# A change to a kernel

A Trainium2 kernel in Tile for eight cores. Each change is traced through the code before it is run; then its result is given, and at the end why.

## The inputs

From the reference program:

~~~python
kernel_name = 'mk_conv_seq_d1_conv_nchw512_364b45'
_drawn_inputs = setup_float32
def setup_float32(seed: int = 0):
    np.random.seed(seed)
    _w = jnp.asarray
    def _rec_inputs():
        import jax
        import jax.numpy as jnp
        _gk = jax.random.key(0)
        x = 7.22e-05 + 1 * jax.random.normal(jax.random.fold_in(_gk, 1), (16, 512, 32, 32), jnp.float32)
        return x
    x = _rec_inputs()
    def _L0_conv_setup():
        import jax, jax.numpy as jnp
        import numpy as np
        NUM_GROUPS = 32
        EPS = 1e-06
        def group_norm(x, gamma, beta):
            B, C, H, W = x.shape
            xg = x.reshape(B, NUM_GROUPS, C // NUM_GROUPS, H, W)
            mean = jnp.mean(xg, axis=(2, 3, 4), keepdims=True)
            var = jnp.var(xg, axis=(2, 3, 4), keepdims=True)
            xn = ((xg - mean) * jax.lax.rsqrt(var + EPS)).reshape(B, C, H, W)
            return xn * gamma[None, :, None, None] + beta[None, :, None, None]
        def conv1x1(x, w, b):
            return jnp.einsum('oc,bchw->bohw', w, x) + b[None, :, None, None]
        key = jax.random.key(0)
        ks = jax.random.split(key, 10)
        B, C, H, W = (16, 512, 32, 32)
        s = 1.0 / np.sqrt(C)
        inp = {'hidden_states': jax.random.normal(ks[0], (B, C, H, W), dtype=jnp.float32), 'norm_gamma': jnp.ones((C,), dtype=jnp.float32), 'norm_beta': jnp.zeros((C,), dtype=jnp.float32), 'wq': jax.random.normal(ks[1], (C, C), dtype=jnp.float32) * s, 'bq': jnp.zeros((C,), dtype=jnp.float32), 'wk': jax.random.normal(ks[2], (C, C), dtype=jnp.float32) * s, 'bk': jnp.zeros((C,), dtype=jnp.float32), 'wv': jax.random.normal(ks[3], (C, C), dtype=jnp.float32) * s, 'bv': jnp.zeros((C,), dtype=jnp.float32), 'wo': jax.random.normal(ks[4], (C, C), dtype=jnp.float32) * s, 'bo': jnp.zeros((C,), dtype=jnp.float32)}
        return inp
    _L0_conv_all = _L0_conv_setup()
    _L0_conv_in = {k: v for k, v in _L0_conv_all.items() if k in ('norm_gamma', 'norm_beta', 'wq', 'bq', 'wk', 'bk', 'wv', 'bv', 'wo', 'bo', )}
    del _L0_conv_all
    return {
        "x": x,
        "L0_conv_norm_gamma": _L0_conv_in["norm_gamma"],
        "L0_conv_norm_beta": _L0_conv_in["norm_beta"],
        "L0_conv_wq": _L0_conv_in["wq"],
        "L0_conv_bq": _L0_conv_in["bq"],
        "L0_conv_wk": _L0_conv_in["wk"],
        "L0_conv_bk": _L0_conv_in["bk"],
        "L0_conv_wv": _L0_conv_in["wv"],
        "L0_conv_bv": _L0_conv_in["bv"],
        "L0_conv_wo": _L0_conv_in["wo"],
        "L0_conv_bo": _L0_conv_in["bo"],
    }
def setup_float32(seed=0):
    import zlib
    import numpy as np
    out = dict(_drawn_inputs(seed))
    spreads = {'L0_conv_norm_gamma': (1.0, 0.2),
     'L0_conv_norm_beta': (0.0, 0.1),
     'L0_conv_bq': (0.0, 0.8),
     'L0_conv_bk': (0.0, 0.8),
     'L0_conv_bv': (0.0, 0.1),
     'L0_conv_bo': (0.0, 0.1)}
    factors = {}
    for name, (base, spread) in spreads.items():
        noise = np.random.default_rng([zlib.crc32(name.encode()), seed]).standard_normal(out[name].shape)
        drawn = base * np.exp(spread * noise) if base else spread * noise
        out[name] = jnp.asarray(drawn.astype(out[name].dtype))
    for name, factor in factors.items():
        out[name] = (out[name] * factor).astype(out[name].dtype)
    return out
def setup_inputs():
    return {k: jnp.asarray(v).astype(jnp.bfloat16) for k, v in setup_float32(0).items()}
~~~

## The kernel

This version passes the check below.

~~~python
from contextlib import ExitStack
import concourse.bass as bass
from concourse import mybir
from concourse.libnrt import PhysicalAddress, logical_to_physical_core_id, get_dma_mask_from_physical
from concourse.masks import make_identity
F32, BF16 = mybir.dt.float32, mybir.dt.bfloat16
ACT = mybir.ActivationFunctionType
ALU = mybir.AluOpType
AX = mybir.AxisListType
ET = mybir.EngineType
C, N, P = 512, 1024, 128
CT, JT = C // P, N // P
EPS = 1e-6
SWQ = ((0, 1), (0, 3), (1, 2), (2, 0), (3, 1))
SCALE = float(C) ** -0.5
def input_shard_spec():
    return {"x": (("core_a", "core_b", "hbm"), None, None, None)}
def arm_info(arm):
    base = arm.logical - arm.logical % 8
    phys = [logical_to_physical_core_id(base + r, arm.node_id_4) for r in range(8)]
    return arm.logical % 8, phys, PhysicalAddress.from_phys(phys[0], node_id=arm.node_id_4)
def popc(m):
    return bin(m).count("1")
def kernel(tc, ins, outs):
    nc = tc.nc
    x, out = ins["x"], outs[0]
    w = {k: ins["L0_conv_" + k] for k in ("norm_gamma", "norm_beta", "wq", "bq", "wk", "bk", "wv", "bv", "wo", "bo")}
    pid = nc.sync.partition_id()
    is0 = pid == 0
    o5 = out.rearrange("(r b) (t p) h w -> b t p r (h w)", b=2, p=P)
    with ExitStack() as st:
        const = st.enter_context(tc.tile_pool(name="const", bufs=1))
        big = st.enter_context(tc.tile_pool(name="big", bufs=1))
        small = st.enter_context(tc.tile_pool(name="small", bufs=3))
        pp = st.enter_context(tc.tile_pool(name="pp", bufs=4))
        otp = st.enter_context(tc.tile_pool(name="otp", bufs=4))
        psS = st.enter_context(tc.tile_pool(name="psS", bufs=3, space=bass.MemoryType.PSUM))
        psA = st.enter_context(tc.tile_pool(name="psA", bufs=2, space=bass.MemoryType.PSUM))
        xs = [const.tile([P, CT, N], BF16, name=f"x{b}") for b in range(2)]
        wqk = big.tile([P, 2, CT, C], BF16, name="wqk", tag="Pt", bufs=2)
        wvo = big.tile([P, 2, CT, C], BF16, name="wvo", tag="Pt", bufs=2)
        wos = otp.tile([64, C], BF16, name="wos", tag="ot")
        wall = const.tile([P, 8, CT, 64], BF16, name="wall")
        recs = [const.tile([P, CT, 7, 512], BF16, name=f"rec{i}") for i in range(3)]
        rech = const.tile([P, 2, CT, 7, 256], BF16, name="rech")
        cc = st.enter_context(tc.collective(replica_groups=[list(range(8))], shared_outs=[wall[:], rech[:]] + [r_[:] for r_ in recs], sems=17))
        st.enter_context(tc.manual_schedule(engines={ET.PE, ET.DVE, ET.Activation, ET.SP}))
        semi = iter(cc.sems)
        zt = const.tile([P, 256], BF16, name="zt")
        nc.vector.memset(zt[:], 0.0)
        def load_x(b, ts=range(CT)):
            for t in ts:
                nc.sync.dma_start(out=xs[b][:, t, :], in_=x[b, t * P:(t + 1) * P].rearrange("p h w -> p (h w)"))
        def wview(k, lo, n):
            return w[k].rearrange("(t p) c -> p t c", p=P)[:, lo:lo + n, :]
        load_x(0)
        for t in range(CT):
            for i, k in enumerate(("wq", "wk")):
                nc.sync.dma_start(out=wqk[:, i, t:t + 1, :], in_=wview(k, t, 1))
        vrow = const.tile([4 * CT, P], BF16, name="vrow")
        for n_, k in enumerate(("bq", "norm_gamma", "norm_beta", "bo")):
            nc.gpsimd.dma_start(out=vrow[n_ * CT:(n_ + 1) * CT, :], in_=w[k].rearrange("(t p) -> t p", p=P))
        bvb = otp.tile([P, C], BF16, name="bvb", tag="ot")
        nc.sync.dma_start(out=wos[:], in_=w["wo"][bass.ds(pid * 64, 64), :])
        nc.sync.dma_start(out=wvo[:, 0], in_=wview("wv", 0, 4))
        load_x(1)
        nc.sync.dma_start(out=wvo[:, 1], in_=wview("wo", 0, 4))
        nc.sync.dma_start(out=bvb[:], in_=w["bv"].rearrange("(o c) -> o c", o=1).to_broadcast([P, C]))
        ident = const.tile([P, P], BF16, name="ident")
        make_identity(nc, ident[:])
        grp = const.tile([P, P], F32, name="grp")
        nc.gpsimd.memset(grp[:], 1.0 / 16.0)
        g3 = grp[:].rearrange("p (g s) -> p g s", s=16)
        nc.gpsimd.affine_select(out=g3, in_=g3, pattern=[[-16, 8], [0, 16]], compare_op=ALU.is_ge, fill=0.0, base=0, channel_multiplier=1)
        nc.gpsimd.affine_select(out=g3, in_=g3, pattern=[[16, 8], [0, 16]], compare_op=ALU.is_ge, fill=0.0, base=15, channel_multiplier=-1)
        grph = const.tile([P, P], F32, name="grph")
        nc.gpsimd.tensor_scalar(out=grph[:], in0=grp[:], scalar1=0.5, scalar2=None, op0=ALU.mult)
        mhalf = const.tile([P, CT], F32, name="mhalf")
        nc.gpsimd.memset(mhalf[:], -0.5)
        def spin(n):
            warm = psA.tile([P, 256], F32, name="warm", tag="ps")
            for _ in range(n):
                nc.tensor.matmul(warm[:], lhsT=zt[:, :P], rhs=zt[:], start=True, stop=True)
        mt = [psS.tile([P, n, 512], F32, name=f"M{n}", tag="S") for n in (1, 1, 2)]
        mps = [mt[0][:, 0], mt[1][:, 0], mt[2][:, 0], mt[2][:, 1]]
        def do_M(ks):
            for k in ks:
                for m in range(CT):
                    nc.tensor.matmul(mps[m], lhsT=wqk[:, 0, k, m * P:(m + 1) * P], rhs=wqk[:, 1, k, :], start=(k == 0), stop=(k == CT - 1))
        vec = const.tile([P, 4, CT], BF16, name="vec")
        wtmp = otp.tile([P, 2, CT, 64], BF16, name="wtmp", tag="ot")
        wosT, wmine = wtmp[:, 0], wtmp[:, 1]
        hs = big.tile([P, CT, N], BF16, name="h")
        gab = [None, None]
        def gn_stats(b):
            st2 = small.tile([P, CT + 1, 2], F32, name=f"st2{b}", bufs=1)
            for t in range(CT):
                halves = 1 if b == 0 and t == 3 else 2
                if b == 0 and t in (1, 3):
                    n, d = (N, 1) if t == 1 else (512, 4)
                    i = xs[b][:, t, N - n:]
                    nc.scalar.activation(out=hs[:, 0, :n], in_=i, func=ACT.Copy, scale=1.0 / n, accum_out=st2[:, d, 0:1])
                    nc.scalar.activation(out=hs[:, 1, :n], in_=i, func=ACT.Square, scale=float(n) ** -0.5, accum_out=st2[:, d, 1:2])
                    if t == 1:
                        continue
                bs = small.tile([P, 2, 6], F32, name="bs")
                for h_ in range(halves):
                    nc.vector.bn_stats(out=bs[:, h_, :], in_=xs[b][:, t, h_ * 512:(h_ + 1) * 512])
                nc.vector.bn_aggr(out=st2[:, t, :], in_=bs[:, :halves])
                nc.vector.scalar_tensor_tensor(out=st2[:, t, 1:2], in0=st2[:, t, 0:1], scalar=st2[:, t, 0:1], in1=st2[:, t, 1:2], op0=ALU.mult, op1=ALU.add)
            return st2
        def gn_coef(b, st2):
            gp = psA.tile([P, CT, 2], F32, name="gp", tag="ps")
            if b == 0:
                nc.tensor.matmul(gp[:, :3], lhsT=grp[:], rhs=st2[:, :3], start=True, stop=True)
                nc.tensor.matmul(gp[:, 3], lhsT=grph[:], rhs=st2[:, 3], start=True, stop=False)
                nc.tensor.matmul(gp[:, 3], lhsT=grph[:], rhs=st2[:, 4], start=False, stop=True)
            else:
                nc.tensor.matmul(gp[:], lhsT=grp[:], rhs=st2[:, :CT], start=True, stop=True)
            g = small.tile([P, CT, 2], F32, name="g", bufs=1)
            nc.vector.tensor_copy(out=g[:], in_=gp[:])
            var = small.tile([P, CT], F32, name="var", bufs=1)
            nc.vector.tensor_mul(out=var[:], in0=g[:, :, 0], in1=g[:, :, 0])
            nc.vector.tensor_sub(out=var[:], in0=g[:, :, 1], in1=var[:])
            nc.vector.tensor_scalar(out=var[:], in0=var[:], scalar1=0.0, scalar2=EPS, op0=ALU.max, op1=ALU.add)
            rstd = small.tile([P, CT], F32, name="rstd", bufs=1)
            if b == 0:
                nc.scalar.activation(out=var[:], in_=var[:], func=ACT.Ln)
                nc.scalar.activation(out=rstd[:], in_=var[:], func=ACT.Exp, scale=-0.5)
                nc.vector.tensor_copy(out=vec[:].rearrange("p a t -> p (a t)"), in_=vps[:])
            else:
                nc.gpsimd.tensor_tensor(out=rstd[:], in0=var[:], in1=mhalf[:], op=ALU.pow)
            mg = small.tile([P, CT], F32, name="mg", bufs=1)
            nc.vector.tensor_mul(out=mg[:], in0=g[:, :, 0], in1=vec[:, 1, :])
            def fin():
                gn_fin(b, rstd, mg)
            return fin
        def gn_fin(b, rstd, mg):
            ga = small.tile([P, CT], F32, name=f"ga{b}", bufs=1)
            nc.vector.tensor_mul(out=ga[:], in0=rstd[:], in1=vec[:, 1, :])
            gb = small.tile([P, CT], F32, name=f"gb{b}", bufs=1)
            nc.vector.tensor_mul(out=gb[:], in0=rstd[:], in1=mg[:])
            nc.vector.tensor_sub(out=gb[:], in0=vec[:, 2, :], in1=gb[:])
            gab[b] = ga, gb
        def gn_apply(b, t, lo, hi, eng):
            ga, gb = gab[b]
            o, i = hs[:, t, lo:hi], xs[b][:, t, lo:hi]
            if eng is nc.scalar:
                eng.activation(out=o, in_=i, func=ACT.Identity, scale=ga[:, t:t + 1], bias=gb[:, t:t + 1])
            else:
                eng.tensor_scalar(out=o, in0=i, scalar1=ga[:, t:t + 1], scalar2=gb[:, t:t + 1], op0=ALU.mult, op1=ALU.add)
        msb = const.tile([P, CT, C], BF16, name="msb")
        spin(28)
        st20 = gn_stats(0)
        do_M((0,))
        vps = psA.tile([P, 4 * CT], BF16, name="vps", tag="ps")
        nc.tensor.transpose(vps[:], vrow[:], ident[:4 * CT, :4 * CT])
        fin0 = gn_coef(0, st20)
        do_M((1,))
        fin0()
        do_M((2, 3))
        tpw = psA.tile([P, CT, 64], BF16, name="tpw", tag="ps")
        for k in range(CT):
            nc.tensor.transpose(tpw[:, k, :], wos[:, k * P:(k + 1) * P], ident[:64, :64])
        for m in range(3):
            nc.scalar.copy(out=msb[:, m, :], in_=mps[m])
        wbp = psS.tile([P, CT], F32, name="wbp", tag="S")
        for m in range(CT):
            for k in range(CT):
                nc.tensor.matmul(wbp[:, m:m + 1], lhsT=wqk[:, 1, k, m * P:(m + 1) * P], rhs=vec[:, 0, k:k + 1], start=(k == 0), stop=(k == CT - 1))
        wb = const.tile([P, CT], F32, name="wb")
        for lo in (0, 512):
            for t in range(CT):
                gn_apply(0, t, lo, lo + 512, nc.gpsimd if t == 3 else nc.vector)
            if lo == 0:
                nc.vector.tensor_copy(out=msb[:, 3, :], in_=mps[3])
                nc.vector.tensor_scalar(out=wb[:], in0=wbp[:], scalar1=SCALE, scalar2=None, op0=ALU.mult)
        nc.scalar.copy(out=wosT, in_=tpw[:])
        def do_W():
            wp = psA.tile([P, CT, 64], F32, name="wp", tag="ps")
            for m in range(CT):
                for k in range(CT):
                    nc.tensor.matmul(wp[:, m, :], lhsT=wvo[:, 0, k, m * P:(m + 1) * P], rhs=wosT[:, k, :], start=(k == 0), stop=(k == CT - 1))
            nc.vector.tensor_copy(out=wmine, in_=wp[:])
            sem = next(semi)
            inc = cc.remote_dma_broadcast_einops(wall[:], wmine, remote_sem=sem, repeat="R p t f -> S p R t f")
            cc.wait_inc(sem, inc, acquire=[wall[:]])
        st, Pts, prs, norms, pend = {}, {}, {}, [], []
        def pop(n=1):
            for _ in range(n):
                if pend:
                    pend.pop(0)()
        def flush():
            while norms:
                norms.pop(0)()
        turn = [0]
        def acc():
            turn[0] += 1
            if turn[0] % 3:
                return psA.tile([P, 512], F32, name="ps")
            return psS.tile([P, 512], F32, name="acc", tag="S")
        def do_T(b):
            T = st["T"] = big.tile([P, CT, 2, 512], BF16, name="T")
            for ih in range(2):
                for m in range(CT):
                    ps = acc()
                    for k in range(CT):
                        nc.tensor.matmul(ps[:], lhsT=msb[:, k, m * P:(m + 1) * P], rhs=hs[:, k, ih * 512:(ih + 1) * 512], start=(k == 0), stop=(k == CT - 1))
                    o, i = T[:, m, ih], ps[:]
                    if (b, ih) != (1, 1):
                        o = o.rearrange("p (t a r) -> p a t r", t=4, a=4)
                        i = i.rearrange("p (a t r) -> p a t r", a=4, t=4)
                    nc.scalar.activation(out=o, in_=i, func=ACT.Identity, bias=wb[:, m:m + 1], scale=SCALE)
                    pop()
                    if (b, ih, m) == (0, 0, 2):
                        do_W()
                        st["gn1"] = gn_stats(1)
        bo2 = const.tile([P, CT], F32, name="bo2")
        def do_bo2():
            for t in range(CT):
                wo_t = wvo[:, 1, t, :]
                nc.vector.scalar_tensor_tensor(out=wo_t, in0=wo_t, scalar=1.0, in1=bvb[:], op0=ALU.mult, op1=ALU.mult, accum_out=bo2[:, t:t + 1])
            nc.vector.tensor_add(out=bo2[:], in0=bo2[:], in1=vec[:, 3, :])
        def do_V(b):
            V = st["V"] = big.tile([P, JT, C], BF16, name="V")
            for j in range(JT):
                ps = acc()
                for k in range(CT):
                    nc.tensor.matmul(ps[:].rearrange("p (r f) -> p r f", r=8), lhsT=hs[:, k, j * P:(j + 1) * P], rhs=wall[:, :, k, :], start=(k == 0), stop=(k == CT - 1))
                if b == 0 and j == 0:
                    nc.vector.tensor_copy(out=V[:, j, :], in_=ps[:])
                else:
                    nc.scalar.copy(out=V[:, j, :], in_=ps[:])
                pop()
                if b == 0 and j == 5:
                    do_bo2()
        def s_tile(T, ih, it, post):
            S = psS.tile([P, N], F32, name="S")
            for jh in range(2):
                for k in range(CT):
                    nc.tensor.matmul(S[:, jh * 512:(jh + 1) * 512], lhsT=T[:, k, ih, it * P:(it + 1) * P], rhs=hs[:, k, jh * 512:(jh + 1) * 512], start=(k == 0), stop=(k == CT - 1))
            nm = small.tile([P, 1], F32, name="nm")
            nc.vector.tensor_reduce(out=nm[:], in_=S[:], axis=AX.X, op=ALU.max, negate=True)
            pr = pp.tile([P, N], BF16, name="pr")
            ls = small.tile([P, 1], F32, name="ls")
            nc.scalar.activation(out=pr[:], in_=S[:], func=ACT.Exp, bias=nm[:], scale=1.0, accum_out=ls[:])
            def norm():
                rl = small.tile([P, 1], F32, name="rl")
                nc.vector.reciprocal(out=rl[:], in_=ls[:])
                nc.vector.tensor_scalar(out=pr[:], in0=pr[:], scalar1=rl[:], scalar2=None, op0=ALU.mult)
            flush()
            norms.append(norm)
            if post is None:
                prs[ih, it] = pr
            else:
                pend.append(lambda: (flush() if it == 3 else None, post(pr, it)))
        def do_S0(b, ih):
            Pt = big.tile([P, 4, JT, 4, 32], BF16, name="Pt", bufs=2)
            PT = Pts[b, ih] = big.tile([P, 4, JT, P], BF16, name="PT", bufs=2)
            def post(pr, it):
                nc.vector.transpose(out=Pt[:, :, :, it, :].rearrange("p b j r -> p j b r"), in_=pr[:].rearrange("p (j b c) -> p j b c", j=JT, b=4))
                if it == 3:
                    for a in range(4):
                        for b_ in range(4):
                            dst, src = PT[32 * b_:32 * b_ + 32, a], Pt[32 * a:32 * a + 32, b_]
                            if a == b_:
                                (nc.vector if b else nc.gpsimd).tensor_copy(out=dst.rearrange("p j (t r) -> p j t r", t=4), in_=src)
                                continue
                            eng = nc.gpsimd if b and (a, b_) in SWQ else nc.sync
                            eng.dma_start(out=dst.rearrange("p j r -> p (j r)"), in_=src.rearrange("p j t r -> p (j t r)"))
            for it in range(4):
                s_tile(st["T"], ih, it, post)
                if (b, ih, it) == (0, 0, 0):
                    fin = gn_coef(1, st["gn1"])
                if (b, ih, it) == (0, 0, 2):
                    fin()
        def send(dsts, ots, m_list, b, osl):
            sem = next(semi)
            for arm in tc.SwitchCoreId([ET.Pool]):
                r, phys, pa = arm_info(arm)
                if r == 0:
                    cc.wait_entry_barrier(synchronizes=[wall[:]])
                    tot = sum(popc(get_dma_mask_from_physical(p_, phys[0])) for p_ in phys[1:]) * len(dsts)
                    cc.wait_inc(sem, tot, acquire=dsts)
                else:
                    for d, o in zip(dsts, ots):
                        cc.remote_dma(d[:, r - 1], o, remote_sem=sem, pid=pa.pnc, routing_id=pa.rid, dma_engine_mask=get_dma_mask_from_physical(phys[r], phys[0]))
            stores.append((dsts, ots, m_list, b, osl))
            if not pend:
                flush_stores()
        stores = []
        def flush_stores():
            while stores:
                store(*stores.pop(0))
        def store(dsts, ots, m_list, b, osl):
            for d, o, m in zip(dsts, ots, m_list):
                nc.sync.dma_start(out=o5[b, m, :, 0, osl], in_=o, cond=is0, cond_hint=True)
                nc.sync.dma_start(out=o5[b, m, :, 1:8, osl], in_=d, cond=is0, cond_hint=True)
        def do_U(b, ih, ms, group, h_=None):
            V, PT = st["V"], Pts[b, ih]
            n_ = 512 if h_ is None else 256
            i0 = ih * 512 + (h_ or 0) * 256
            dsts, ots, ml = [], [], []
            for m in ms:
                ps = acc()
                for j in range(JT):
                    lhsT = V[:, j, m * P:(m + 1) * P]
                    if (b, ih) != (1, 1):
                        nc.tensor.matmul(ps[:].rearrange("p (a f) -> p a f", a=4), lhsT=lhsT, rhs=PT[:, :, j, :], start=(j == 0), stop=(j == JT - 1))
                    else:
                        c0 = (h_ or 0) * 256
                        nc.tensor.matmul(ps[:, :n_], lhsT=lhsT, rhs=PT[:, j, c0:c0 + n_], start=(j == 0), stop=(j == JT - 1))
                pop(3 if m == 1 else 1)
                ot = otp.tile([P, 512], BF16, name="ot") if (b, ih) == (0, 0) else st["ol"][:, ih * b, m, (h_ or 0) * 256:]
                nc.vector.scalar_tensor_tensor(out=ot[:, :n_], in0=ps[:, :n_], scalar=bo2[:, m:m + 1], in1=xs[b][:, m, i0:i0 + n_], op0=ALU.add, op1=ALU.add)
                dsts.append(recs[b * 2 + ih][:, m] if h_ is None else rech[:, h_, m])
                ots.append(ot[:, :n_])
                ml.append(m)
                if len(dsts) == group:
                    send(dsts, ots, ml, b, slice(i0, i0 + n_))
                    dsts, ots, ml = [], [], []
        def tp(ih, it):
            if (1, ih) not in Pts:
                Pts[1, ih] = big.tile([P, JT, 512], BF16, name="PT", tag="PT", bufs=2)
            if (ih, it) == (1, 3):
                for j0, e in ((0, nc.vector.tensor_copy), (4, nc.scalar.copy)):
                    t_ = psS.tile([P, 4, P], BF16, name="tp", tag="S")
                    for j in range(4):
                        nc.tensor.transpose(t_[:, j, :], prs[ih, it][:, (j0 + j) * P:(j0 + j + 1) * P], ident[:])
                    e(out=Pts[1, ih][:, j0:j0 + 4, it * P:(it + 1) * P], in_=t_[:])
                return
            t_ = psS.tile([P, JT, P], BF16, name="tp", tag="S")
            for j in range(JT):
                nc.tensor.transpose(t_[:, j, :], prs[ih, it][:, j * P:(j + 1) * P], ident[:])
            e = nc.scalar.copy if ih and it % 2 == 0 else nc.vector.tensor_copy
            e(out=Pts[1, ih][:, :, it * P:(it + 1) * P], in_=t_[:])
        def do_S1(ih, it):
            s_tile(st["T"], ih, it, None)
        do_T(0)
        do_S0(0, 0)
        do_V(0)
        do_S0(0, 1)
        for t in range(CT):
            gn_apply(1, t, 0, N, nc.scalar)
        do_U(0, 0, range(4), 2)
        do_T(1)
        st["ol"] = big.tile([P, 1, CT, 512], BF16, name="ol0", tag="Pt", bufs=2)
        do_U(0, 1, range(4), 2)
        do_S0(1, 0)
        do_V(1)
        st["ol"] = big.tile([P, 2, CT, 512], BF16, name="ol", tag="Pt", bufs=2)
        do_S1(1, 0)
        do_S1(1, 1)
        do_U(1, 0, (0, 1, 2), 1)
        tp(1, 0)
        flush()
        do_U(1, 0, (3,), 1)
        tp(1, 1)
        do_S1(1, 2)
        do_U(1, 1, (0,), 1, 0)
        do_S1(1, 3)
        do_U(1, 1, (1, 2), 1, 0)
        flush()
        tp(1, 2)
        do_U(1, 1, (3,), 1, 0)
        tp(1, 3)
        do_U(1, 1, range(4), 1, 1)
~~~

## The check

Each version is built for the chip and then run in the instruction-level simulator with its race detector on. The run must end, and the outputs must be finite and agree with the reference within bounds. A version can fail by a data race, a semaphore race, a deadlock, NaN or inf, wrong values, a read of memory that it has not written, or a refusal by the build. The simulator fills memory that was never written with NaN and refuses most reads of bytes that still belong to an earlier tile. Tile gives a tile its slot at its first write; tiles of one tag take their slots in the order in which the code first writes them, while other ready work may be reordered; a deadlock over slots is found when the kernel is built.

## Change 1, to the kernel above

~~~diff
--- before.py
+++ after.py
@@ -75,8 +75,6 @@
         nc.gpsimd.affine_select(out=g3, in_=g3, pattern=[[16, 8], [0, 16]], compare_op=ALU.is_ge, fill=0.0, base=15, channel_multiplier=-1)
         grph = const.tile([P, P], F32, name="grph")
         nc.gpsimd.tensor_scalar(out=grph[:], in0=grp[:], scalar1=0.5, scalar2=None, op0=ALU.mult)
-        mhalf = const.tile([P, CT], F32, name="mhalf")
-        nc.gpsimd.memset(mhalf[:], -0.5)
         def spin(n):
             warm = psA.tile([P, 256], F32, name="warm", tag="ps")
             for _ in range(n):
@@ -117,21 +115,17 @@
                 nc.tensor.matmul(gp[:, 3], lhsT=grph[:], rhs=st2[:, 4], start=False, stop=True)
             else:
                 nc.tensor.matmul(gp[:], lhsT=grp[:], rhs=st2[:, :CT], start=True, stop=True)
-            g = small.tile([P, CT, 2], F32, name="g", bufs=1)
-            nc.vector.tensor_copy(out=g[:], in_=gp[:])
             var = small.tile([P, CT], F32, name="var", bufs=1)
-            nc.vector.tensor_mul(out=var[:], in0=g[:, :, 0], in1=g[:, :, 0])
-            nc.vector.tensor_sub(out=var[:], in0=g[:, :, 1], in1=var[:])
-            nc.vector.tensor_scalar(out=var[:], in0=var[:], scalar1=0.0, scalar2=EPS, op0=ALU.max, op1=ALU.add)
+            mean = small.tile([P, CT], F32, name="mean", bufs=1)
+            nc.vector.tensor_copy(out=mean[:], in_=gp[:, :, 0])
+            nc.vector.tensor_mul(out=var[:], in0=mean[:], in1=mean[:])
+            nc.vector.scalar_tensor_tensor(out=var[:], in0=gp[:, :, 1], scalar=EPS, in1=var[:], op0=ALU.add, op1=ALU.subtract)
             rstd = small.tile([P, CT], F32, name="rstd", bufs=1)
+            nc.gpsimd.tensor_scalar(out=rstd[:], in0=var[:], scalar1=EPS, scalar2=-0.5, op0=ALU.max, op1=ALU.pow)
             if b == 0:
-                nc.scalar.activation(out=var[:], in_=var[:], func=ACT.Ln)
-                nc.scalar.activation(out=rstd[:], in_=var[:], func=ACT.Exp, scale=-0.5)
                 nc.vector.tensor_copy(out=vec[:].rearrange("p a t -> p (a t)"), in_=vps[:])
-            else:
-                nc.gpsimd.tensor_tensor(out=rstd[:], in0=var[:], in1=mhalf[:], op=ALU.pow)
             mg = small.tile([P, CT], F32, name="mg", bufs=1)
-            nc.vector.tensor_mul(out=mg[:], in0=g[:, :, 0], in1=vec[:, 1, :])
+            nc.vector.tensor_mul(out=mg[:], in0=mean[:], in1=vec[:, 1, :])
             def fin():
                 gn_fin(b, rstd, mg)
             return fin
@@ -152,17 +146,13 @@
         msb = const.tile([P, CT, C], BF16, name="msb")
         spin(28)
         st20 = gn_stats(0)
-        do_M((0,))
+        do_M((0, 1))
         vps = psA.tile([P, 4 * CT], BF16, name="vps", tag="ps")
         nc.tensor.transpose(vps[:], vrow[:], ident[:4 * CT, :4 * CT])
         fin0 = gn_coef(0, st20)
-        do_M((1,))
+        do_M((2, 3))
         fin0()
-        do_M((2, 3))
-        tpw = psA.tile([P, CT, 64], BF16, name="tpw", tag="ps")
-        for k in range(CT):
-            nc.tensor.transpose(tpw[:, k, :], wos[:, k * P:(k + 1) * P], ident[:64, :64])
-        for m in range(3):
+        for m in range(CT):
             nc.scalar.copy(out=msb[:, m, :], in_=mps[m])
         wbp = psS.tile([P, CT], F32, name="wbp", tag="S")
         for m in range(CT):
@@ -173,9 +163,12 @@
             for t in range(CT):
                 gn_apply(0, t, lo, lo + 512, nc.gpsimd if t == 3 else nc.vector)
             if lo == 0:
-                nc.vector.tensor_copy(out=msb[:, 3, :], in_=mps[3])
                 nc.vector.tensor_scalar(out=wb[:], in0=wbp[:], scalar1=SCALE, scalar2=None, op0=ALU.mult)
-        nc.scalar.copy(out=wosT, in_=tpw[:])
+        def do_wosT():
+            tpw = psA.tile([P, CT, 64], BF16, name="tpw", tag="ps")
+            for k in range(CT):
+                nc.tensor.transpose(tpw[:, k, :], wos[:, k * P:(k + 1) * P], ident[:64, :64])
+            nc.scalar.copy(out=wosT, in_=tpw[:])
         def do_W():
             wp = psA.tile([P, CT, 64], F32, name="wp", tag="ps")
             for m in range(CT):
@@ -212,6 +205,8 @@
                         i = i.rearrange("p (a t r) -> p a t r", a=4, t=4)
                     nc.scalar.activation(out=o, in_=i, func=ACT.Identity, bias=wb[:, m:m + 1], scale=SCALE)
                     pop()
+                    if (b, ih, m) == (0, 0, 0):
+                        do_wosT()
                     if (b, ih, m) == (0, 0, 2):
                         do_W()
                         st["gn1"] = gn_stats(1)
~~~

### Trace

1. Hunks in order.
 - `mhalf` and its memset go.
 - In `gn_coef`, `g` [P,CT,2] gives way to `mean` [P,CT]. The variance becomes one `scalar_tensor_tensor` that reads PSUM `gp`. `rstd` becomes one Pool `tensor_scalar` (max, pow) for both batches, so ACT's Ln/Exp and the Pool `tensor_tensor` go.
 - `do_M` is regrouped from (0),(1),(2,3) to (0,1),(2,3). All four `mps` are now copied by ACT.
 - The `tpw` transposes leave this place, as do the DVE copy of `mps[3]` and the early copy to `wosT`.
 - `do_wosT` is new: a psA tile of tag "ps", four transposes and one ACT copy.
 - `do_T` calls it at (0,0,0).

2. Are any removed names still used? `mhalf` had one reader, `in1=mhalf[:]`, deleted here. `g` was read for `var` and `mg`; both now take `mean` or `gp`. `gn_fin` takes `rstd` and `mg` only. No dangling name remains.

3. Does the new variance give the same number? Before it was max(E2 − mean², 0) + EPS. Now `in0=gp[:, :, 1], scalar=EPS, in1=var[:], op0=ALU.add, op1=ALU.subtract` gives (E2 + EPS) − mean². Pool then computes max(that, EPS)^(−0.5). Since max(v+EPS, EPS) = max(v,0)+EPS, the results agree up to rounding. The inputs are near unit normal, so v is near 1 and adding 1e-6 before the subtraction costs only fp32 rounding. With the base at least 1e-6, pow meets no zero or negative. The operand order matters: subtract is (in0 op scalar) − in1, the same order in which `gn_stats` uses this instruction for mean·mean + var.

4. Are the operands legal? `mean` copies `gp[:, :, 0]`, one PSUM input, fp32, step 2: aligned to 4 bytes. The `scalar_tensor_tensor` has one PSUM tensor and one SBUF tensor; the Trainium skill's PSUM page allows a VectorE instruction at most one PSUM tensor input, and that holds. Its output is `var` over its own in1, same dtype and same pattern, so each element is read before it is replaced. The Pool op reads `var` and writes `rstd`, both SBUF, so the rule that GpSimd cannot reach PSUM is kept. Max exists on the engine's path, and pow was issued on Pool before in the tensor form. The Trainium skill does not say whether its tensor-scalar form accepts pow; the printed code gives no sign against it, and the two immediates are plain floats.

5. Who writes each value before it is read? DVE writes `mean`, `var` (multiply), then `var` (final). Pool reads `var` on another engine; Tile tracks that read-after-write and emits the wait. `fin0` multiplies `rstd` on DVE, again tracked. For b = 0, `vec` is copied from `vps` before `mg` reads `vec[:, 1, :]`; that order is unchanged. For b = 1, `vec` already exists.

6. Can the single-slot tags stall? `mean`, `var`, `rstd` and `mg` have bufs=1. The b = 0 tiles have their last readers in `gn_coef(0)`, in Pool's `rstd`, or in `fin0()`. All are issued before `gn_coef(1)` in `do_S0(0,0)` at it = 0. Pool's `rstd` for b = 0 depends only on DVE's earlier `var`, so release does not wait on anything later. Space barely moves: `mhalf` and `g` leave, one small `mean` arrives.

7. Does the regrouped `do_M` harm accumulation? Each `mps[m]` is 512 fp32, one 2 KiB bank: `mt[0]` one, `mt[1]` one, `mt[2]` two. The trips are still k = 0 (start), 1, 2, 3 (stop), in order for each m. `gp` and `vps` lie in psA's two other banks. The `start` flags of one bank therefore never clear another's. Within `gp`, the `[:, :3]` group closes first, then column pair 3 starts; the clear affects bits only, and nothing adds to the first three again. `do_M((0,1))` needs `wqk` t = 0 and 1, loaded by SP DMAs with no dependence on later PE work.

8. Does the psS rotation close? Three slots of two banks: `mt0`, `mt1`, `mt2`, then `wbp` reuses the slot of `mt0`. `wbp`'s matmuls wait for ACT's copy of `mps[0]`; ACT's four copies wait only for `do_M((2,3))`, ahead of `wbp` on PE. The first `acc` of tag S comes at turn 3, taking `mt1`'s slot once copy m = 1 is done. Then turn 6 finds `mt2`, now released by two ACT copies instead of ACT plus DVE. No cycle arises.

9. Does the psA rotation close with `tpw` moved? Slots s0 and s1. `warm` s0; `vps` s1; `gp` s0 after the spin matmuls; T's m = 0 `ps` s0 after DVE's last read of `gp`; `tpw` s1 after DVE copies `vps`; m = 1 `ps` s0 after ACT's m = 0 activation; m = 2 is psS; `wp` s1 after ACT's copy to `wosT`. In each case the releasing instruction precedes the new write in program order, and none of those releases needs PE work beyond it. Could ACT block? Its order is activation m = 0, then the `wosT` copy. Activation m = 0 needs `wb`, which needs `wbp` and DVE's first-half applies, all ahead of it. PE issues the `tpw` transposes right after the m = 0 matmuls, so the copy is fed.

10. Is `wosT` filled before `do_W`? The call at m = 0 precedes `do_W()` at m = 2. `wp`'s matmuls read `wosT[:, k, :]` written by ACT; the tile dependency covers this across engines. `wos` is loaded on SP well ahead and stays held until these transposes. In tag "ot" with four slots, the order of first writes remains `wos`, `bvb`, `wtmp`, then the `ot` tiles. `wtmp` has its own third slot, and the first reuse of `wos`'s slot comes in `do_U(0,0)`, long after `do_wosT`. Shapes: `wos[:, k*128:(k+1)*128]` is [64,128], its transpose [128,64], matching `tpw[:, k, :]`, both BF16.

11. What waits left with the DVE copy of `mps[3]`? `msb[:, 3]` is now written by ACT; `do_T` reads k = 3 on PE through a tracked dependency. The DVE `wb` scale keeps its own wait on `wbp`. The `hs` scratch writes by ACT in `gn_stats(0)` still precede the applies and are tracked. No semaphore of `cc` is drawn anew: `do_W` still takes the first.

12. Weighing: no fault was found. The riskiest new access is `tpw` and `wosT` moved into `do_T`; it closes because `if (b, ih, m) == (0, 0, 0): do_wosT()` runs two trips before `do_W()` and every psA release is already issued. The residual doubt is the Pool max/pow instruction being refused. The forecast is a pass.

Verdict before the run: it passes the check (chance of passing: 88 in 100).

### Result

The version was refused by the build.

~~~text
AssertionError: tensor_scalar on nc.gpsimd: op0=max and op1=pow must each be one of bypass, add, subtract, mult, max, min, is_equal, is_gt, is_ge, is_le, is_lt, the Pool engine's TENSOR_SCALAR op set (neuron-cc: NCC_IXCG966 "Instruction engine check failed (Pool)"; a bit-vector op pair is a Vector-engine-only form there, NCC_IBIR766). not_equal and the bit-vector ops run on nc.vector.tensor_scalar; divide, pow, mod and abs_max on neither engine's tensor_scalar
~~~

## Trying a fix

The build refuses a `tensor_scalar` on `nc.gpsimd` with op0=max and op1=pow: max is in Pool's printed set, pow is not, and the message allows pow on neither engine's `tensor_scalar`. Change 1 set this off with the `rstd` line in `gn_coef`, which put `scalar2=-0.5, op1=ALU.pow` in place of the tensor form and dropped `mhalf`. Steps 4 and 12 voiced the doubt without settling it. A repair that keeps the power on Pool has to supply the exponent as a tensor: the passing kernel built `tensor_tensor` with `op=ALU.pow` against `mhalf`. The clamp at EPS stays a legal Pool `tensor_scalar` with max alone, so both batches keep their `rstd` on Pool and ACT's Ln stays out. The other Pool `tensor_scalar` calls use only mult, or mult and add.

~~~diff
--- before.py
+++ after.py
@@ -76,4 +76,6 @@
         grph = const.tile([P, P], F32, name="grph")
         nc.gpsimd.tensor_scalar(out=grph[:], in0=grp[:], scalar1=0.5, scalar2=None, op0=ALU.mult)
+        mhalf = const.tile([P, CT], F32, name="mhalf")
+        nc.gpsimd.memset(mhalf[:], -0.5)
         def spin(n):
             warm = psA.tile([P, 256], F32, name="warm", tag="ps")
@@ -122,5 +124,6 @@
             nc.vector.scalar_tensor_tensor(out=var[:], in0=gp[:, :, 1], scalar=EPS, in1=var[:], op0=ALU.add, op1=ALU.subtract)
             rstd = small.tile([P, CT], F32, name="rstd", bufs=1)
-            nc.gpsimd.tensor_scalar(out=rstd[:], in0=var[:], scalar1=EPS, scalar2=-0.5, op0=ALU.max, op1=ALU.pow)
+            nc.gpsimd.tensor_scalar(out=rstd[:], in0=var[:], scalar1=EPS, scalar2=None, op0=ALU.max)
+            nc.gpsimd.tensor_tensor(out=rstd[:], in0=rstd[:], in1=mhalf[:], op=ALU.pow)
             if b == 0:
                 nc.vector.tensor_copy(out=vec[:].rearrange("p a t -> p (a t)"), in_=vps[:])
~~~

Pow returns to the form that the passing kernel built, and max alone is in the printed set. The second Pool instruction rewrites `rstd` element for element, on the same partitions, and Tile tracks the dependency. Space grows by `mhalf`, 16 bytes per partition before padding, which the original also held. The remaining risk is a second fault behind the refusal, in the moved `tpw` or the PSUM rotation; both were traced without finding a cycle. Chance of passing: 90 in 100.

The patched version passed the check.

The run confirms that the build accepts max alone in Pool's `tensor_scalar` and pow in its `tensor_tensor`, and that the moved lines pass with them; the patched version was not run on a chip. The patch cures the fault for the check. It gives up the single Pool instruction and the removal of `mhalf`. An exponent held in a tensor is needed only while the power stays on Pool; for b = 0 the passing kernel built the same power with ACT's Ln and Exp. The clamp could also sit on `nc.vector`, where the kernel before the change had its max.

## Why change 1 failed

The rule comes from the message: each op of a Pool `tensor_scalar` has to be in that instruction's own set. It is an assertion on the ops named, so no data, schedule or slot enters into it. Before the change, `op=ALU.pow` stood only in a `tensor_tensor`, for b = 1, with `mhalf` as the exponent; b = 0 took its power through ACT's Ln and Exp.

On a chip. The build refuses this version, so no program exists and nothing reaches a chip.

The trace in hindsight. Step 4 went wrong. It noted that "pow was issued on Pool before in the tensor form", left open whether the tensor-scalar form accepts it, and closed with "the printed code gives no sign against it". That treats missing evidence as permission, and lets an op allowed in one instruction pass for another on the same engine.

The printed code did hold a hint: the passing kernel spends a whole [P, CT] tile, `mhalf`, on a constant −0.5 that an immediate would carry if the tensor-scalar form took pow. Its Pool `tensor_scalar` calls use only mult in `grph`, and mult and add in `gn_apply`. The diff deletes exactly that tile. Step 2 saw the deletion and tested only for dangling names. The hint is not proof; the exact op set is in the message alone.

Step 12 named this instruction as the residual doubt, yet ranked the moved `tpw` and `wosT` as the riskiest new access. Steps 3 and 5 reason about the values and waits of an instruction that is never built. The slot walks in steps 8 and 9 find no fault, and the patched version passes with those lines kept.

To carry over. When a change moves an op such as pow from `tensor_tensor` to `tensor_scalar`, check that the op belongs to that instruction's set on that engine; its use in the tensor form proves nothing, and a constant tile being deleted is a reason to ask why it was there.
